# Cross-attention with top-half token selection, then a quantized convolutional feed-forward layer

A Trainium2 kernel in raw Bass, and a series of changes to it. Each change is traced through the code, then its result is given.

The kernel handles 32 batches as 8 groups of 4, and each engine runs its own instruction block over those groups. In the first stage PE projects the normalised input and the context, ACT and GpSimd split q and k into three BF16 parts, DVE picks the top half of the tokens by q norm, and SP stores the operands to DRAM scratch. In the second stage SP reloads them into three rotating sets of `qop`, `kop` and `vop`, and PE, DVE and ACT work through 16 units per group: scores, row maxima, exponentials and weighted sums in PSUM. The third stage computes the quantized convolutional feed-forward layer and SP stores the result. All order between engines, and between dependent DVE steps, comes from counted semaphore waits.

## The inputs

The reference program's inputs, by name, type and shape:

~~~text
x: float32 [32, 128, 128]
ctx_1024: float32 [32, 128, 128]
L0_xattn_Wq: float32 [128, 128]
L0_xattn_bq: float32 [128]
L0_xattn_Wk: float32 [128, 128]
L0_xattn_bk: float32 [128]
L0_xattn_Wv: float32 [128, 128]
L0_xattn_bv: float32 [128]
L0_xattn_Wo: float32 [128, 128]
L0_xattn_bo: float32 [128]
L0_ffn_w1: float32 [512, 128]
L0_ffn_conv_w: float32 [512, 1, 3]
L0_ffn_conv_b: float32 [512]
L0_ffn_w2: float32 [128, 512]
~~~

## The kernel

This version passes the check below.

~~~python
from contextlib import ExitStack
import concourse.bass as bass
from concourse import mybir
F32 = mybir.dt.float32
BF16 = mybir.dt.bfloat16
ALU = mybir.AluOpType
ACT = mybir.ActivationFunctionType
AX = mybir.AxisListType
ROUND = 1.5 * 2.0 ** 23
MASKED = -1.0e30
SMALLEST = 1e-5
EPS = 1e-5
def xattn_ffn_kernel(nc, x, ctx_in, Wq, bq, Wk, bk, Wv, bv, Wo, bo, w1, conv_w, conv_b, w2, out):
    B, T, D = x.shape
    H, DK = 16, 8
    HID = w1.shape[0]
    CT = HID // 128
    TAPS = conv_w.shape[2]
    G = 4
    NG = B // G
    GT = G * T
    GH = G * H
    NSEL = T // 2
    HP = H // 2
    PARTS = 3
    NPROD = 48
    KS = NPROD + 1
    KT = NPROD + 3
    VW = DK + 1
    UNITS = 16
    NBUF = 3
    SRING, TRING, PRING = 3, 2, 3
    SCALE = float(DK) ** -0.5
    LOADS = 15
    scr_q = nc.dram_tensor("scr_q", (NG, PARTS, D, GT), BF16).ap()
    scr_k = nc.dram_tensor("scr_k", (NG, PARTS, D, GT), BF16).ap()
    scr_v = nc.dram_tensor("scr_v", (NG, 128, GH * VW), F32).ap()
    scr_m = nc.dram_tensor("scr_m", (NG, GH, T), BF16).ap()
    x_g = x.rearrange("(g b) t d -> g t b d", b=G)
    ctx_g = ctx_in.rearrange("(g b) t d -> g t b d", b=G)
    out_g = out.rearrange("(g b) t d -> g t b d", b=G)
    with ExitStack() as ctx:
        def sb(name, shape, dt):
            return ctx.enter_context(nc.sbuf_tensor(name, shape, dt))
        def sem(name):
            return ctx.enter_context(nc.semaphore(name))
        bank = [ctx.enter_context(nc.psum_tensor(f"bank{i}", [128, 512], F32)) for i in range(8)]
        ident = sb("ident", [128, 128], F32)
        ones = sb("ones", [128, 128], F32)
        minus_half = sb("minus_half", [128, G], F32)
        wq_sb = sb("wq_sb", [D, D], F32)
        wk_sb = sb("wk_sb", [D, D], F32)
        wqp = sb("wqp", [D, D], F32)
        wkp = sb("wkp", [D, D], F32)
        wv_sb = sb("wv_sb", [D, D], F32)
        wo_sb = sb("wo_sb", [D, D], F32)
        bq_c = sb("bq_c", [D, 1], F32)
        bk_c = sb("bk_c", [D, 1], F32)
        bv_r = sb("bv_r", [128, D], F32)
        bo_r = sb("bo_r", [128, D], F32)
        w1_n = sb("w1_n", [128, CT, D], F32)
        w2_n = sb("w2_n", [128, HID], F32)
        cw = sb("cw", [128, CT, TAPS], F32)
        cb = sb("cb", [128, CT], F32)
        wabs = sb("wabs", [128, 2], F32)
        wsc = sb("wsc", [128, 2], F32)
        winv = sb("winv", [128, 2], F32)
        wtmp = sb("wtmp", [128, 512], F32)
        wtap = sb("wtap", [128, CT, TAPS, D], F32)
        w2t = sb("w2t", [128, CT, D], BF16)
        w1t = sb("w1t", [D, CT, TAPS, 128], F32)
        x_all = sb("x_all", [128, B * D], F32)
        mask_all = sb("mask_all", [128, B * H], F32)
        ctx_sb = sb("ctx_sb", [128, GT], F32)
        stats = sb("stats", [128, G, 6], F32)
        mv = sb("mv", [128, G, 2], F32)
        vare = sb("vare", [128, G], F32)
        rstd = sb("rstd", [128, G], F32)
        xn = sb("xn", [128, GT], F32)
        xT = sb("xT", [128, GT], F32)
        cT = sb("cT", [128, GT], F32)
        q32 = sb("q32", [128, GT], F32)
        k32 = sb("k32", [128, GT], F32)
        qr = sb("qr", [128, GT], F32)
        kr = sb("kr", [128, GT], F32)
        qp = sb("qp", [128, PARTS, GT], BF16)
        kp = sb("kp", [128, PARTS, GT], BF16)
        vx = sb("vx", [128, GH, VW], F32)
        sq = sb("sq", [128, GT], F32)
        norm2 = sb("norm2", [128, GH], F32)
        work = sb("work", [GH, T], F32)
        top8 = sb("top8", [GH, NSEL // 8, 8], F32)
        maskT = sb("maskT", [GH, T], F32)
        negmask = sb("negmask", [GH, T], BF16)
        qop = [sb(f"qop{i}", [128, HP, GT], BF16) for i in range(NBUF)]
        kop = [sb(f"kop{i}", [128, HP, GT], BF16) for i in range(NBUF)]
        vop = [sb(f"vop{i}", [128, GH, VW], F32) for i in range(NBUF)]
        negmax = [sb(f"negmax{i}", [128, H], F32) for i in range(2)]
        nmT = [sb(f"nmT{i}", [H, 2, T], BF16) for i in range(2)]
        probs = [sb(f"probs{i}", [128, 512], F32) for i in range(PRING)]
        ctxU = sb("ctxU", [128, 512], F32)
        rden = sb("rden", [128, H], F32)
        rmask = sb("rmask", [128, H], F32)
        ctxn = sb("ctxn", [128, H, DK], F32)
        ctxT = sb("ctxT", [128, T], F32)
        xn2 = sb("xn2", [128, G, D], F32)
        xr = sb("xr", [128, G, D], F32)
        amax = sb("amax", [128, G], F32)
        amaxc = sb("amaxc", [128, G], F32)
        arec = sb("arec", [128, G], F32)
        asc = sb("asc", [128, G], F32)
        ainv = sb("ainv", [128, G], F32)
        xqT = sb("xqT", [128, G, T + 2], F32)
        z = sb("z", [128, CT, GT], F32)
        zs = sb("zs", [128, CT, GT], F32)
        zi = sb("zi", [128, CT, GT], BF16)
        zmax = sb("zmax", [128, G], F32)
        zmaxc = sb("zmaxc", [128, G], F32)
        zrec = sb("zrec", [128, G], F32)
        zsc = sb("zsc", [128, G], F32)
        zinv = sb("zinv", [128, G], F32)
        zout = sb("zout", [128, G], F32)
        diag = sb("diag", [128, G, 128], F32)
        scb = sb("scb", [128, GT], F32)
        osb = sb("osb", [128, GT], F32)
        names = """spare wp_ok const_p w_in w2_in const_z const_i const_v w_step wabs_ps wtr_ps w_sb
            x_in ctx_in_s st_q st_k st_v st_m
            stat_step var_ok rstd_ok xn_ok xT_ps cT_ps xT_sb cT_sb q_ps k_ps v_ps q32_ok qhi_ok k32_ok khi_ok
            n_ps sq_ok norm_ok nT_ps work_ok top_step maskT_ok negm_ok m_ps mask_ok v_sb
            qr_ok kr_ok qmid_ok kmid_ok qlo_ok klo_ok xbo_ok
            s_done max_ok t_done exp_ok pv_unit pv_b cU_ok nat_ps att_step ctxn_ok cT2_ps cT2_sb proj_ps x1_ok
            nm_ps nm_hi nm_ok
            stat3 var3 rstd3 f_step xq_ok xqT_ps xqT_sb y_ps z_ok zt_ps zmax_ok diag_ok sc_ps scb_ok
            zs_ok zi_ok o_ps o_ok out_st""".split()
        S = {n: sem(n) for n in names}
        op_in = [sem(f"op_in{i}") for i in range(NBUF)]
        nm_in = [sem(f"nm_in{i}") for i in range(G)]
        def apart(eng, s, n):
            eng.wait_ge(s, n)
            eng.sem_inc(S["spare"], 1)
        def grp(t, g):
            return t[:, bass.ds(g * GT, GT)]
        block = ctx.enter_context(nc.Block())
        psX, psC, psQ, psK, psV, psN, psM, psW = bank
        sbank, tbank, pvbank, natbank, mbank = bank[0:3], bank[3:5], bank[5], bank[6], bank[7]
        ybank, ztbank, scbank, obank, xqbank = bank[0:2], bank[2:4], bank[4], bank[5], bank[6]
        @block.sync
        def _(sp):
            def load_x(g):
                sp.dma_start(grp(x_all, g).rearrange("p (b d) -> p b d", b=G), x_g[g]).then_inc(S["x_in"], 16)
            def load_ctx(g):
                sp.dma_start(ctx_sb[:, :].rearrange("p (b d) -> p b d", b=G), ctx_g[g]).then_inc(S["ctx_in_s"], 16)
            load_x(0)
            load_ctx(0)
            for dst, src in ((wq_sb, Wq), (wk_sb, Wk), (wv_sb, Wv), (wo_sb, Wo)):
                sp.dma_start(dst[:, :], src).then_inc(S["w_in"], 16)
            for dst, src in ((bq_c, bq), (bk_c, bk)):
                for h in range(2):
                    sp.dma_start(dst[64 * h:64 * h + 64, :],
                                 src.rearrange("(h k d a) -> h d k a", h=2, d=DK, a=1)[h],
                                 allow_slow_non_contiguous=True).then_inc(S["w_in"], 16)
            sp.dma_start(bv_r[:, :], bv.partition_broadcast(128)).then_inc(S["w_in"], 16)
            sp.dma_start(bo_r[:, :], bo.partition_broadcast(128)).then_inc(S["w_in"], 16)
            sp.dma_start(w1_n[:, :, :], w1.rearrange("(c p) d -> p c d", p=128)).then_inc(S["w2_in"], 16)
            sp.dma_start(w2_n[:, :], w2).then_inc(S["w2_in"], 16)
            sp.dma_start(cw[:, :, :], conv_w.rearrange("(c p) a k -> p c (a k)", p=128)).then_inc(S["w2_in"], 16)
            for c in range(CT):
                sp.dma_start(cb[:, c:c + 1], conv_b[c * 128:(c + 1) * 128].rearrange("(p a) -> p a", a=1))\
                    .then_inc(S["w2_in"], 16)
            def store(g):
                sp.wait_ge(S["qlo_ok"], g + 1)
                sp.wait_ge(S["qmid_ok"], g + 1)
                sp.wait_ge(S["qhi_ok"], g + 1)
                sp.dma_start(scr_q[g].rearrange("a p t -> p a t"), qp[:, :, :]).then_inc(S["st_q"], 16)
                sp.wait_ge(S["klo_ok"], g + 1)
                sp.wait_ge(S["kmid_ok"], g + 1)
                sp.wait_ge(S["khi_ok"], g + 1)
                sp.dma_start(scr_k[g].rearrange("a p t -> p a t"), kp[:, :, :]).then_inc(S["st_k"], 16)
                sp.wait_ge(S["v_sb"], g + 1)
                sp.dma_start(scr_v[g], vx[:, :, :].rearrange("p h c -> p (h c)")).then_inc(S["st_v"], 16)
                sp.wait_ge(S["negm_ok"], g + 1)
                sp.dma_start(scr_m[g], negmask[:, :]).then_inc(S["st_m"], 16)
            def stage1(g):
                sp.wait_ge(S["x_in"], g * 16)
                load_x(g)
                sp.wait_ge(S["ctx_in_s"], g * 16)
                sp.wait_ge(S["cT_ps"], g)
                load_ctx(g)
            stage1(1)
            store(0)
            with sp.Fori(2, NG) as g:
                stage1(g)
                store(g - 1)
            store(NG - 1)
            def load_ops(g, buf):
                for s in ("st_q", "st_k", "st_v", "st_m"):
                    sp.wait_ge(S[s], 16 * (g + 1))
                inc = op_in[buf]
                for half in range(2):
                    p0 = 64 * half
                    for dst, scr, is_k in ((qop[buf], scr_q, False), (kop[buf], scr_k, True)):
                        src = scr[g].rearrange("a (h d k) t -> h d a (k t)", h=2, d=DK)[half]
                        row = p0
                        for qpart, n in ((0, 3), (1, 2), (2, 1)):
                            if is_k:
                                s = src[:, 0:n]
                            else:
                                s = src[:, qpart:qpart + 1].broadcast_to([DK, n, HP * GT]) if n > 1 else src[:, qpart:qpart + 1]
                            sp.dma_start(dst[row:row + DK * n, :, :].rearrange("p k t -> p (k t)"), s).then_inc(inc, 16)
                            row += DK * n
                    sp.dma_start(kop[buf][p0 + NPROD:p0 + NPROD + 1, :, :].rearrange("p k (b t) -> p k b t", b=G),
                                 scr_m[g].rearrange("(b h k) t -> h k b t", b=G, h=2)[half:half + 1]).then_inc(inc, 16)
                sp.dma_start(vop[buf][:, :, :].rearrange("p h c -> p (h c)"), scr_v[g]).then_inc(inc, 16)
            def move_max(s, b, buf):
                sp.wait_ge(S["nm_ok"], 4 * s + b + 1)
                for half in range(2):
                    for part in range(2):
                        row = 64 * half + KS + part
                        sp.dma_start(qop[buf][row:row + 1, :, b * T:(b + 1) * T],
                                     nmT[b % 2][HP * half:HP * half + HP, part, :]).then_inc(nm_in[b], 16)
            sp.wait_ge(S["const_p"], 2 * NBUF)
            load_ops(0, 0)
            load_ops(1, 1)
            for b in range(3):
                move_max(0, b, 0)
            with sp.Fori(0, 2) as r:
                for j in range(NBUF):
                    s = 3 * r + 2 + j
                    sp.wait_ge(S["pv_unit"], UNITS * (s - 2))
                    load_ops(s, (2 + j) % NBUF)
                    move_max(s - 2, 3, j % NBUF)
                    for b in range(3):
                        move_max(s - 1, b, (1 + j) % NBUF)
            move_max(6, 3, 0)
            for b in range(4):
                move_max(7, b, 1)
            def store_out(g):
                sp.wait_ge(S["o_ok"], g + 1)
                sp.dma_start(out_g[g], osb[:, :].rearrange("p (b d) -> p b d", b=G)).then_inc(S["out_st"], 16)
            with sp.Fori(0, NG) as g:
                store_out(g)
            sp.wait_ge(S["out_st"], 16 * NG)
        @block.gpsimd
        def _(pool):
            pool.memset(ident[:, :], 0.0).then_inc(S["const_z"], 1)
            pool.wait_ge(S["const_z"], 1)
            pool.affine_select(out=ident[:, :], in_=ident[:, :], compare_op=ALU.not_equal, fill=1.0, base=0,
                               pattern=[[-1, 128]], channel_multiplier=1).then_inc(S["const_i"], 1)
            pool.memset(minus_half[:, :], -0.5).then_inc(S["const_z"], 1)
            pool.wait_ge(S["const_z"], 2)
            pool.wait_ge(S["w_in"], 16 * 10)
            def inv_std(ok_in, ok_out, n):
                pool.wait_ge(ok_in, n)
                pool.tensor_tensor(rstd[:, :], vare[:, :], minus_half[:, :], ALU.pow).then_inc(ok_out, 1)
            def split(g):
                for f, part, r, t in (("q", qp, qr, q32), ("k", kp, kr, k32)):
                    pool.wait_ge(S[f + "hi_ok"], g + 1)
                    pool.wait_ge(S[f + "32_ok"], g + 1)
                    if not (isinstance(g, int) and g < 1):
                        pool.wait_ge(S[f + "lo_ok"], g)
                    pool.tensor_tensor(r[:, :], t[:, :], part[:, 0, :], ALU.subtract).then_inc(S[f + "r_ok"], 1)
                for f, part, r in (("q", qp, qr), ("k", kp, kr)):
                    pool.wait_ge(S[f + "mid_ok"], g + 1)
                    pool.tensor_tensor(part[:, 2, :], r[:, :], part[:, 1, :], ALU.subtract).then_inc(S[f + "lo_ok"], 1)
            def add_bo(g):
                pool.wait_ge(S["xn_ok"], g + 1)
                xg = grp(x_all, g).rearrange("p (b d) -> p b d", b=G)
                pool.tensor_tensor(xg, xg, bo_r[:, :].unsqueeze(1).broadcast_to([128, G, D]), ALU.add).then_inc(S["xbo_ok"], 1)
            inv_std(S["var_ok"], S["rstd_ok"], 1)
            add_bo(0)
            split(0)
            inv_std(S["var_ok"], S["rstd_ok"], 2)
            for t in qop + kop:
                pool.memset(t[:, :, :], 1.0).then_inc(S["const_p"], 1)
            with pool.Fori(1, NG - 1) as g:
                add_bo(g)
                split(g)
                inv_std(S["var_ok"], S["rstd_ok"], g + 2)
            add_bo(NG - 1)
            split(NG - 1)
            def stage3(g):
                inv_std(S["var3"], S["rstd3"], g + 1)
                pool.wait_ge(S["scb_ok"], g + 1)
                pool.wait_ge(S["z_ok"], CT * (g + 1))
                for c in range(CT):
                    pool.tensor_tensor(zs[:, c, :], z[:, c, :], scb[:, :], ALU.mult).then_inc(S["zs_ok"], 1)
            stage3(0)
            with pool.Fori(1, NG) as g:
                pool.wait_ge(S["zi_ok"], g)
                stage3(g)
        @block.scalar
        def _(act):
            act.wait_ge(S["w_in"], 16 * 10)
            def parts(g, f, ps, t32, part, bias):
                act.wait_ge(S[f + "_ps"], g + 1)
                if not (isinstance(g, int) and g < 1):
                    act.wait_ge(S[f + "lo_ok"], g)
                    act.wait_ge(S["n_ps"], g)
                    act.wait_ge(S["st_" + f], 16 * g)
                act.activation(t32[:, :], ps[:, :], ACT.Identity, bias=bias[:, 0:1]).then_inc(S[f + "32_ok"], 1)
                act.activation(part[:, 0, :], ps[:, :], ACT.Identity, bias=bias[:, 0:1]).then_inc(S[f + "hi_ok"], 1)
            def stage1(g):
                act.wait_ge(S["xT_ps"], g + 1)
                act.activation(xT[:, :], psX[:, :], ACT.Copy).then_inc(S["xT_sb"], 1)
                act.wait_ge(S["cT_ps"], g + 1)
                if not (isinstance(g, int) and g < 1):
                    act.wait_ge(S["v_ps"], g)
                act.activation(cT[:, :], psC[:, :], ACT.Copy).then_inc(S["cT_sb"], 1)
                parts(g, "q", psQ, q32, qp, bq_c)
                parts(g, "k", psK, k32, kp, bk_c)
                act.wait_ge(S["n_ps"], g + 1)
                if not (isinstance(g, int) and g < 1):
                    act.wait_ge(S["norm_ok"], g)
                act.activation(sq[:, :], psN[:, :], ACT.Square).then_inc(S["sq_ok"], 1)
                for f, part, r in (("q", qp, qr), ("k", kp, kr)):
                    act.wait_ge(S[f + "r_ok"], g + 1)
                    act.activation(part[:, 1, :], r[:, :], ACT.Copy).then_inc(S[f + "mid_ok"], 1)
            stage1(0)
            with act.Fori(1, NG) as g:
                stage1(g)
            def attend(t, j):
                first = isinstance(t, int) and t == 0
                for n in range(UNITS):
                    N = UNITS * t + n
                    act.wait_ge(S["t_done"], N + 1)
                    if not (first and n < PRING):
                        act.wait_ge(S["pv_unit"], N - PRING + 1)
                    act.activation(probs[(UNITS * j + n) % PRING][:, :], tbank[n % TRING][:, :], ACT.Exp,
                                   scale=SCALE).then_inc(S["exp_ok"], 1)
                    beta = 4 * t + n // 4 - 1
                    if not (first and n < 4):
                        if n % 4 == 1:
                            context(beta)
                        if n % 4 == 3:
                            turned(beta)
            def context(beta):
                act.wait_ge(S["pv_unit"], 4 * (beta + 1))
                act.wait_ge(S["nat_ps"], beta)
                act.activation(ctxU[:, :], pvbank[:, :], ACT.Copy).then_inc(S["cU_ok"], 1)
            def turned(beta):
                act.wait_ge(S["cT2_ps"], beta + 1)
                act.wait_ge(S["proj_ps"], beta)
                act.activation(ctxT[:, :], mbank[:, 0:T], ACT.Copy).then_inc(S["cT2_sb"], 1)
            attend(0, 0)
            with act.Fori(0, 2) as r:
                for j in range(3):
                    attend(3 * r + 1 + j, (1 + j) % NBUF)
            attend(7, 1)
            context(4 * NG - 1)
            turned(4 * NG - 1)
            def stage3(g):
                act.wait_ge(S["xqT_ps"], g + 1)
                if not (isinstance(g, int) and g < 1):
                    act.wait_ge(S["y_ps"], CT * g)
                act.activation(xqT[:, :, 1:T + 1], xqbank[:, :].rearrange("p (b t) -> p b t", b=G),
                               ACT.Copy).then_inc(S["xqT_sb"], 1)
                for c in range(CT):
                    act.wait_ge(S["y_ps"], CT * g + c + 1)
                    if not (isinstance(g, int) and g < 1):
                        if c == 0:
                            act.wait_ge(S["zs_ok"], CT * g)
                            act.wait_ge(S["zt_ps"], G * g)
                    act.activation(z[:, c, :], ybank[c % 2][:, :], ACT.Silu, bias=cb[:, c:c + 1]).then_inc(S["z_ok"], 1)
                act.wait_ge(S["sc_ps"], g + 1)
                act.activation(scb[:, :], scbank[:, :], ACT.Copy).then_inc(S["scb_ok"], 1)
            act.wait_ge(S["w2_in"], 16 * (3 + CT))
            stage3(0)
            with act.Fori(1, NG) as g:
                stage3(g)
        @block.vector
        def _(dve):
            dve.memset(ones[:, :], 1.0).then_inc(S["const_v"], 1)
            dve.memset(vx[:, :, :], 1.0).then_inc(S["const_v"], 1)
            dve.memset(xqT[:, :, :], 0.0).then_inc(S["const_v"], 1)
            def stats_of(g, step, ok, count):
                for b in range(G):
                    dve.bn_stats(stats[:, b, :], x_all[:, bass.ds(g * GT + b * D, D)]).then_inc(step, 1)
                apart(dve, step, count * 2 * G + G)
                for b in range(G):
                    dve.bn_aggr(mv[:, b, :], stats[:, b, :]).then_inc(step, 1)
                dve.wait_ge(step, (count + 1) * 2 * G)
                dve.tensor_scalar(vare[:, :], mv[:, :, 1], EPS, None, ALU.add).then_inc(ok, 1)
            def normalise(g, dst):
                for b in range(G):
                    last = dve.tensor_scalar(dst[:, b * D:(b + 1) * D], x_all[:, bass.ds(g * GT + b * D, D)],
                                             mv[:, b, 0:1], rstd[:, b:b + 1], ALU.subtract, ALU.mult)
                return last
            def select(g):
                dve.wait_ge(S["nT_ps"], g + 1)
                dve.tensor_copy(work[:, :], psM[0:GH, 0:T]).then_inc(S["top_step"], 1)
                n = 2 * (NSEL // 8) + 1
                for i in range(NSEL // 8):
                    apart(dve, S["top_step"], n * g + 2 * i + 1)
                    dve.max(top8[:, i, :], work[:, :]).then_inc(S["top_step"], 1)
                    apart(dve, S["top_step"], n * g + 2 * i + 2)
                    dve.match_replace(work[:, :], top8[:, i, :], work[:, :], -1.0).then_inc(S["top_step"], 1)
                dve.wait_ge(S["top_step"], n * (g + 1))
                if not (isinstance(g, int) and g < 1):
                    dve.wait_ge(S["st_m"], 16 * g)
                dve.tensor_scalar(negmask[:, :], work[:, :], 0.0, MASKED, ALU.is_ge, ALU.mult).then_inc(S["negm_ok"], 1)
                dve.tensor_scalar(maskT[:, :], work[:, :], 0.0, None, ALU.is_lt).then_inc(S["maskT_ok"], 1)
            def keep_mask(g):
                dve.wait_ge(S["m_ps"], g + 1)
                dve.tensor_copy(mask_all[:, bass.ds(g * GH, GH)], psM[:, T:T + GH]).then_inc(S["mask_ok"], 1)
            def stage1(g, more):
                first = isinstance(g, int) and g < 1
                dve.wait_ge(S["rstd_ok"], g + 1)
                if not first:
                    dve.wait_ge(S["xT_ps"], g)
                normalise(g, xn).then_inc(S["xn_ok"], 1)
                dve.wait_ge(S["v_ps"], g + 1)
                if not first:
                    dve.wait_ge(S["st_v"], 16 * g)
                dve.tensor_tensor(vx[:, :, 0:DK].rearrange("p (b h) c -> p b h c", b=G),
                                  psV[:, :].rearrange("p (b h c) -> p b h c", b=G, c=DK),
                                  bv_r[:, :].rearrange("p (h c) -> p h c", c=DK).unsqueeze(1).broadcast_to([128, G, H, DK]),
                                  ALU.add).then_inc(S["v_sb"], 1)
                if not first:
                    select(g - 1)
                dve.wait_ge(S["sq_ok"], g + 1)
                dve.tensor_reduce(norm2[:, :], sq[:, :].rearrange("p (h d k) -> p h k d", d=DK, k=HP), AX.X, ALU.add).then_inc(S["norm_ok"], 1)
                if not first:
                    keep_mask(g - 1)
                if more:
                    dve.wait_ge(S["x_in"], 16 * (g + 2))
                    dve.wait_ge(S["xn_ok"], g + 1)
                    stats_of(g + 1, S["stat_step"], S["var_ok"], g + 1)
            dve.wait_ge(S["const_v"], 3)
            dve.wait_ge(S["x_in"], 16)
            stats_of(0, S["stat_step"], S["var_ok"], 0)
            dve.wait_ge(S["w_in"], 16 * 10)
            for dst, src in ((wqp, wq_sb), (wkp, wk_sb)):
                for h in range(2):
                    dve.tensor_copy(dst[:, 64 * h:64 * h + 64].rearrange("p (d k) -> p d k", d=DK),
                                    src[:, 64 * h:64 * h + 64].rearrange("p (k d) -> p d k", d=DK)).then_inc(S["wp_ok"], 1)
            stage1(0, True)
            wstep = [0]
            def chain(ins):
                wstep[0] += 1
                ins.then_inc(S["w_step"], 1)
                dve.wait_ge(S["w_step"], wstep[0])
            dve.wait_ge(S["w2_in"], 16 * (3 + CT))
            chain(dve.tensor_reduce(wabs[:, 0:1], w1_n[:, :, :], AX.XY, ALU.add, apply_absolute_value=True))
            chain(dve.tensor_reduce(wabs[:, 1:2], w2_n[:, :], AX.X, ALU.add, apply_absolute_value=True))
            dve.wait_ge(S["wabs_ps"], 1)
            chain(dve.tensor_scalar(wabs[:, :], psW[:, 0:2], 1.0 / (HID * D), SMALLEST, ALU.mult, ALU.max))
            chain(dve.reciprocal(wsc[:, :], wabs[:, :]))
            chain(dve.reciprocal(winv[:, :], wsc[:, :]))
            w1f = w1_n[:, :, :].rearrange("p c d -> p (c d)")
            for wf, k in ((w1f, 0), (w2_n[:, :], 1)):
                chain(dve.tensor_scalar(wtmp[:, :], wf, wsc[:, k:k + 1], ROUND, ALU.mult, ALU.add))
                chain(dve.tensor_scalar(wtmp[:, :], wtmp[:, :], ROUND, 1.0, ALU.subtract, ALU.min))
                chain(dve.tensor_scalar(wf, wtmp[:, :], -1.0, None, ALU.max))
            chain(dve.tensor_scalar(w1f, w1f, winv[:, 0:1], None, ALU.mult))
            for c in range(CT):
                for k in range(TAPS):
                    chain(dve.tensor_scalar(wtap[:, c, k, :], w1_n[:, c, :], cw[:, c, k:k + 1], None, ALU.mult))
            for i in range(4):
                dve.wait_ge(S["wtr_ps"], i + 1)
                if i < 3:
                    dve.tensor_copy(w1t[:, :, i, :], psW[:, :].rearrange("p (c k) -> p c k", c=CT)).then_inc(S["w_sb"], 1)
                else:
                    dve.tensor_copy(w2t[:, :, :], psW[:, :].rearrange("p (c k) -> p c k", c=CT)).then_inc(S["w_sb"], 1)
            with dve.Fori(1, NG - 1) as g:
                stage1(g, True)
            stage1(NG - 1, False)
            select(NG - 1)
            keep_mask(NG - 1)
            def maximum(s, j, n):
                N = UNITS * s + n
                dve.wait_ge(S["s_done"], N + 1)
                b, half, q4 = n // 4, n % 2, n % 4 // 2
                if n % 4 == 0 and not (isinstance(s, int) and s == 0 and n < 8):
                    dve.wait_ge(S["nm_ps"], 4 * s + b - 1)
                h0 = HP * half + 4 * q4
                dve.tensor_reduce(negmax[b % 2][:, h0:h0 + 4],
                                  sbank[(UNITS * j + n) % SRING][:, :].rearrange("p (h k) -> p h k", h=4),
                                  AX.X, ALU.max, negate=True).then_inc(S["max_ok"], 1)
            def split_max(sb_index, b):
                dve.wait_ge(S["nm_ps"], sb_index + 1)
                if b >= 2:
                    pass
                dve.tensor_copy(nmT[b % 2][:, 0, :], mbank[0:H, 0:T]).then_inc(S["nm_hi"], 1)
                dve.wait_ge(S["nm_hi"], sb_index + 1)
                dve.tensor_tensor(nmT[b % 2][:, 1, :], mbank[0:H, 0:T], nmT[b % 2][:, 0, :],
                                  ALU.subtract).then_inc(S["nm_ok"], 1)
            def weigh(beta):
                dve.wait_ge(S["nat_ps"], beta + 1)
                nat = natbank[:, :].rearrange("p (h r) -> p h r", r=32)
                dve.reciprocal(rden[:, :], nat[:, :, DK]).then_inc(S["att_step"], 1)
                dve.wait_ge(S["att_step"], 2 * beta + 1)
                dve.tensor_tensor(rmask[:, :], rden[:, :], mask_all[:, bass.ds(beta * H, H)], ALU.mult)\
                    .then_inc(S["att_step"], 1)
                dve.wait_ge(S["att_step"], 2 * beta + 2)
                dve.wait_ge(S["cT2_ps"], beta)
                dve.tensor_tensor(ctxn[:, :, :], nat[:, :, 0:DK], rmask[:, :].unsqueeze(2).broadcast_to([128, H, DK]),
                                  ALU.mult).then_inc(S["ctxn_ok"], 1)
            def residual(beta):
                dve.wait_ge(S["proj_ps"], beta + 1)
                xb = x_all[:, bass.ds(beta * D, D)]
                dve.tensor_tensor(xb, mbank[:, 0:D], xb, ALU.add).then_inc(S["x1_ok"], 1)
            def attend(s, sj, t):
                for n in range(UNITS):
                    if s is not None:
                        maximum(s, sj, n)
                    if n % 4 == 0:
                        if t is not None and not (isinstance(t, int) and t == 0 and n < 8):
                            residual(4 * t + n // 4 - 2)
                    if n % 4 == 2:
                        sbatch = (4 * s if s is not None else 4 * NG) + n // 4 - 1
                        b = (n // 4 - 1) % 4
                        if (s is not None or n == 2) and not (isinstance(s, int) and s == 0 and n < 4):
                            if not (isinstance(s, int) and (s == 0 and b < 2)):
                                prev = (b - 2) % 4
                                rounds = (s if s is not None else NG) - (1 if n < 4 else 0) - (1 if b < 2 else 0)
                                if not (isinstance(rounds, int) and rounds < 0):
                                    dve.wait_ge(nm_in[prev], 64 * (rounds + 1))
                            split_max(sbatch, b)
                        if t is not None and not (isinstance(t, int) and t == 0 and n < 4):
                            weigh(4 * t + n // 4 - 1)
            dve.memset(pvbank[:, :], 0.0).then_inc(S["const_v"], 1)
            dve.wait_ge(S["xbo_ok"], NG)
            attend(0, 0, None)
            attend(1, 1, 0)
            with dve.Fori(0, 2) as r:
                for j in range(3):
                    attend(3 * r + 2 + j, (2 + j) % NBUF, 3 * r + 1 + j)
            attend(None, None, 7)
            residual(4 * NG - 2)
            weigh(4 * NG - 1)
            residual(4 * NG - 1)
            def stage3(g):
                first = isinstance(g, int) and g < 1
                nf = 9 + 2 * G
                def f(k):
                    dve.wait_ge(S["f_step"], nf * g + k)
                if not first:
                    pass
                stats_of(g, S["stat3"], S["var3"], g)
                dve.wait_ge(S["rstd3"], g + 1)
                normalise(g, xn2[:, :, :].rearrange("p b d -> p (b d)")).then_inc(S["f_step"], 1)
                f(1)
                dve.tensor_reduce(amax[:, :], xn2[:, :, :], AX.X, ALU.max, apply_absolute_value=True).then_inc(S["f_step"], 1)
                f(2)
                dve.tensor_scalar(amaxc[:, :], amax[:, :], SMALLEST, None, ALU.max).then_inc(S["f_step"], 1)
                f(3)
                dve.reciprocal(arec[:, :], amaxc[:, :]).then_inc(S["f_step"], 1)
                f(4)
                dve.tensor_scalar(asc[:, :], arec[:, :], 127.0, None, ALU.mult).then_inc(S["f_step"], 1)
                f(5)
                dve.reciprocal(ainv[:, :], asc[:, :]).then_inc(S["f_step"], 1)
                for b in range(G):
                    dve.tensor_scalar(xr[:, b, :], xn2[:, b, :], asc[:, b:b + 1], ROUND, ALU.mult, ALU.add)\
                        .then_inc(S["f_step"], 1)
                f(6 + G)
                if not first:
                    dve.wait_ge(S["xqT_ps"], g)
                for b in range(G):
                    last = dve.tensor_scalar(xn[:, b * D:(b + 1) * D], xr[:, b, :], ROUND, ainv[:, b:b + 1],
                                             ALU.subtract, ALU.mult)
                last.then_inc(S["xq_ok"], 1)
                for b in range(G):
                    dve.wait_ge(S["zt_ps"], G * g + b + 1)
                    dve.tensor_reduce(zmax[:, b:b + 1], ztbank[b % 2][:, :], AX.X, ALU.max, apply_absolute_value=True)\
                        .then_inc(S["zmax_ok"], 1)
                dve.wait_ge(S["zmax_ok"], G * (g + 1))
                dve.tensor_scalar(zmaxc[:, :], zmax[:, :], SMALLEST, None, ALU.max).then_inc(S["f_step"], 1)
                f(7 + G)
                dve.reciprocal(zrec[:, :], zmaxc[:, :]).then_inc(S["f_step"], 1)
                f(8 + G)
                dve.tensor_scalar(zsc[:, :], zrec[:, :], 127.0, None, ALU.mult).then_inc(S["f_step"], 1)
                f(9 + G)
                for b in range(G):
                    last = dve.tensor_scalar(diag[:, b, :], ident[:, :], zsc[:, b:b + 1], None, ALU.mult)
                    last.then_inc(S["f_step"], 1)
                f(nf)
                dve.reciprocal(zinv[:, :], zsc[:, :]).then_inc(S["diag_ok"], 1)
                dve.wait_ge(S["diag_ok"], 2 * g + 1)
                dve.tensor_scalar(zout[:, :], zinv[:, :], winv[:, 1:2], None, ALU.mult).then_inc(S["diag_ok"], 1)
                if not first:
                    dve.wait_ge(S["o_ps"], g)
                for c in range(CT):
                    dve.wait_ge(S["zs_ok"], CT * g + c + 1)
                    last = dve.tensor_scalar(zi[:, c, :], zs[:, c, :], ROUND, ROUND, ALU.add, ALU.subtract)
                last.then_inc(S["zi_ok"], 1)
                dve.wait_ge(S["o_ps"], g + 1)
                if not first:
                    dve.wait_ge(S["out_st"], 16 * g)
                for b in range(G):
                    last = dve.scalar_tensor_tensor(out=osb[:, b * D:(b + 1) * D], in0=obank[:, b * D:(b + 1) * D],
                                                    scalar=zout[:, b:b + 1], in1=x_all[:, bass.ds(g * GT + b * D, D)],
                                                    op0=ALU.mult, op1=ALU.add)
                last.then_inc(S["o_ok"], 1)
            dve.wait_ge(S["x1_ok"], B)
            stage3(0)
            with dve.Fori(1, NG) as g:
                stage3(g)
        @block.tensor
        def _(pe):
            pe.wait_ge(S["const_i"], 1)
            pe.wait_ge(S["const_v"], 3)
            pe.wait_ge(S["w_in"], 16 * 10)
            def four(dst, src):
                for b in range(4):
                    last = pe.transpose(dst[:, b * 128:(b + 1) * 128], src(b), ident[:, :])
                return last
            def norms(g):
                if not (isinstance(g, int) and g < 1):
                    pe.wait_ge(S["mask_ok"], g)
                apart(pe, S["norm_ok"], g + 1)
                pe.transpose(psM[0:GH, 0:T], norm2[:, :], ident[:, :]).then_inc(S["nT_ps"], 1)
            def masks(g):
                apart(pe, S["maskT_ok"], g + 1)
                pe.transpose(psM[:, T:T + GH], maskT[:, :], ident[0:GH, 0:GH]).then_inc(S["m_ps"], 1)
            def stage1(g):
                first = isinstance(g, int) and g < 1
                if not first:
                    norms(g - 1)
                pe.wait_ge(S["xn_ok"], g + 1)
                four(psX, lambda b: xn[:, b * 128:(b + 1) * 128]).then_inc(S["xT_ps"], 1)
                pe.wait_ge(S["ctx_in_s"], 16 * (g + 1))
                four(psC, lambda b: ctx_sb[:, b * 128:(b + 1) * 128]).then_inc(S["cT_ps"], 1)
                pe.wait_ge(S["xT_sb"], g + 1)
                if not first:
                    pe.wait_ge(S["qhi_ok"], g)
                if first:
                    pe.wait_ge(S["wp_ok"], 4)
                pe.matmul(psQ[:, :], wqp[:, :], xT[:, :], start=True, stop=True).then_inc(S["q_ps"], 1)
                pe.wait_ge(S["cT_sb"], g + 1)
                if not first:
                    pe.wait_ge(S["khi_ok"], g)
                pe.matmul(psK[:, :], wkp[:, :], cT[:, :], start=True, stop=True).then_inc(S["k_ps"], 1)
                if not first:
                    pe.wait_ge(S["v_sb"], g)
                for b in range(G):
                    last = pe.matmul(psV[:, b * 128:(b + 1) * 128], cT[:, b * 128:(b + 1) * 128], wv_sb[:, :],
                                     start=True, stop=True)
                last.then_inc(S["v_ps"], 1)
                pe.wait_ge(S["q32_ok"], g + 1)
                if not first:
                    pe.wait_ge(S["sq_ok"], g)
                four(psN, lambda b: q32[:, b * 128:(b + 1) * 128]).then_inc(S["n_ps"], 1)
                if not first:
                    masks(g - 1)
            stage1(0)
            pe.wait_ge(S["w_step"], 2)
            pe.matmul(psW[:, 0:2], ones[:, :], wabs[:, :], start=True, stop=True).then_inc(S["wabs_ps"], 1)
            pe.wait_ge(S["w_step"], 12 + CT * TAPS)
            for i in range(4):
                if i:
                    pe.wait_ge(S["w_sb"], i)
                src = (lambda c: wtap[:, c, i, :]) if i < 3 else (lambda c: w2_n[:, c * 128:(c + 1) * 128])
                four(psW, src).then_inc(S["wtr_ps"], 1)
            with pe.Fori(1, NG) as g:
                stage1(g)
            norms(NG - 1)
            masks(NG - 1)
            pe.wait_ge(S["w_sb"], 4)
            pe.wait_ge(S["mask_ok"], NG)
            pe.wait_ge(S["sq_ok"], NG)
            pe.wait_ge(S["khi_ok"], NG)
            pe.wait_ge(S["v_sb"], NG)
            pe.wait_ge(S["const_v"], 4)
            def s_unit(s, j, n):
                b, half, q4 = n // 4, n % 2, n % 4 // 2
                N = UNITS * s + n
                if not (isinstance(s, int) and s == 0 and n < SRING):
                    pe.wait_ge(S["max_ok"], N - SRING + 1)
                p0 = 64 * half
                dst = sbank[(UNITS * j + n) % SRING]
                for i in range(4):
                    k = 4 * q4 + i
                    yield pe.matmul(dst[:, i * T:(i + 1) * T], qop[j][p0:p0 + KS, k, b * T:(b + 1) * T],
                                    kop[j][p0:p0 + KS, k, b * T:(b + 1) * T], start=True, stop=True)
            def t_unit(t, j, n):
                b, half, q4 = n // 4, (n + 1) % 2, n % 4 // 2
                N = UNITS * t + n
                if not (isinstance(t, int) and t == 0 and n < TRING):
                    pe.wait_ge(S["exp_ok"], N - TRING + 1)
                if n % 4 == 0:
                    pe.wait_ge(nm_in[b], 64 * (t + 1))
                p0 = 64 * half
                for i in range(4):
                    k = 4 * q4 + i
                    yield pe.matmul(tbank[n % TRING][:, i * T:(i + 1) * T], kop[j][p0:p0 + KT, k, b * T:(b + 1) * T],
                                    qop[j][p0:p0 + KT, k, b * T:(b + 1) * T], start=True, stop=True)
            def pv_of(t, j, n):
                b, half, q4 = n // 4, (n + 1) % 2, n % 4 // 2
                pe.wait_ge(S["exp_ok"], UNITS * t + n + 1)
                if n % 4 == 0 and not (isinstance(t, int) and t == 0 and n == 0):
                    pe.wait_ge(S["cU_ok"], 4 * t + b)
                w = 2 * half + q4
                for i in range(4):
                    h = HP * half + 4 * q4 + i
                    last = pe.matmul(pvbank[32 * i:32 * i + VW, w * T:(w + 1) * T], vop[j][:, b * H + h, :],
                                     probs[(UNITS * j + n) % PRING][:, i * T:(i + 1) * T], start=True, stop=True)
                last.then_inc(S["pv_unit"], 1)
            def natural(beta):
                pe.wait_ge(S["cU_ok"], beta + 1)
                pe.wait_ge(S["ctxn_ok"], beta)
                four(natbank, lambda w: ctxU[:, w * T:(w + 1) * T]).then_inc(S["nat_ps"], 1)
            def turn_max(sbatch, b):
                pe.wait_ge(S["max_ok"], 4 * (sbatch + 1))
                pe.transpose(mbank[0:H, 0:T], negmax[b % 2][:, :], ident[:, :]).then_inc(S["nm_ps"], 1)
            def turn_ctx(beta):
                pe.wait_ge(S["ctxn_ok"], beta + 1)
                pe.transpose(mbank[:, 0:T], ctxn[:, :, :].rearrange("p h d -> p (h d)"), ident[:, :])\
                    .then_inc(S["cT2_ps"], 1)
            def project(beta):
                pe.wait_ge(S["cT2_sb"], beta + 1)
                pe.matmul(mbank[:, 0:D], ctxT[:, :], wo_sb[:, :], start=True, stop=True).then_inc(S["proj_ps"], 1)
            def attend(s, sj, t, tj):
                tfirst = t is None or (isinstance(t, int) and t == 0)
                if s is not None:
                    if isinstance(s, int):
                        loads = s // NBUF
                    else:
                        loads = s_loads(s, sj)
                    pe.wait_ge(op_in[sj], 16 * LOADS * (loads + 1))
                for n in range(UNITS):
                    su = s_unit(s, sj, n) if s is not None else None
                    tu = t_unit(t, tj, n) if t is not None else None
                    for i in range(4):
                        if su is not None:
                            ms = next(su)
                        if tu is not None:
                            mt = next(tu)
                    if su is not None:
                        ms.then_inc(S["s_done"], 1)
                    if tu is not None:
                        mt.then_inc(S["t_done"], 1)
                        if n > 0:
                            pv_of(t, tj, n - 1)
                        elif not tfirst:
                            pv_of(t - 1, (tj - 1) % NBUF, UNITS - 1)
                    if n % 4 == 0 and t is not None and not (tfirst and n < 8):
                        project(4 * t + n // 4 - 2)
                    if n % 4 == 1:
                        if t is not None and not (tfirst and n < 4):
                            natural(4 * t + n // 4 - 1)
                        sbatch = (4 * s if s is not None else 4 * NG) + n // 4 - 1
                        if (s is not None or n == 1) and not (isinstance(s, int) and s == 0 and n < 4):
                            if t is not None and not (tfirst and n < 8):
                                pe.wait_ge(S["x1_ok"], 4 * t + n // 4 - 1)
                            elif not (isinstance(s, int) and s == 0 and n == 5):
                                pe.wait_ge(S["nm_ok"], sbatch)
                            turn_max(sbatch, (n // 4 - 1) % 4)
                    if n % 4 == 3 and t is not None and not (tfirst and n < 4):
                        if s is not None:
                            pe.wait_ge(S["nm_ok"], 4 * s + n // 4)
                        elif n == 3:
                            pe.wait_ge(S["nm_ok"], 4 * NG)
                        else:
                            pe.wait_ge(S["x1_ok"], 4 * t + n // 4 - 1)
                        turn_ctx(4 * t + n // 4 - 1)
            pe.wait_ge(S["const_v"], 3)
            attend(0, 0, None, None)
            attend(1, 1, 0, 0)
            with pe.Fori(0, 2) as r:
                s_loads = lambda s, sj: r + (1 if sj != 2 else 0)
                for j in range(3):
                    attend(3 * r + 2 + j, (2 + j) % NBUF, 3 * r + 1 + j, (1 + j) % NBUF)
            attend(None, None, 7, 1)
            pv_of(7, 1, UNITS - 1)
            project(4 * NG - 2)
            natural(4 * NG - 1)
            pe.wait_ge(S["x1_ok"], 4 * NG - 1)
            turn_ctx(4 * NG - 1)
            project(4 * NG - 1)
            pe.wait_ge(S["max_ok"], UNITS * NG)
            pe.wait_ge(S["exp_ok"], UNITS * NG)
            pe.wait_ge(S["x1_ok"], 4 * NG)
            pe.wait_ge(S["ctxn_ok"], 4 * NG)
            def stage3(g):
                first = isinstance(g, int) and g < 1
                pe.wait_ge(S["xq_ok"], g + 1)
                four(xqbank, lambda b: xn[:, b * 128:(b + 1) * 128]).then_inc(S["xqT_ps"], 1)
                pe.wait_ge(S["xqT_sb"], g + 1)
                for c in range(CT):
                    if not (first and c < 2):
                        pe.wait_ge(S["z_ok"], CT * g + c - 1)
                    for k in range(TAPS):
                        last = pe.matmul(ybank[c % 2][:, :], w1t[:, c, k, :], xqT[:, :, k:k + T],
                                         start=(k == 0), stop=(k == TAPS - 1))
                    last.then_inc(S["y_ps"], 1)
                pe.wait_ge(S["z_ok"], CT * (g + 1))
                for b in range(G):
                    if not (first and b < 2):
                        pe.wait_ge(S["zmax_ok"], G * g + b - 1)
                    four(ztbank[b % 2], lambda c: z[:, c, b * T:(b + 1) * T]).then_inc(S["zt_ps"], 1)
                pe.wait_ge(S["f_step"], (9 + 2 * G) * (g + 1))
                for b in range(G):
                    last = pe.matmul(scbank[:, b * T:(b + 1) * T], ones[:, :], diag[:, b, :], start=True, stop=True)
                last.then_inc(S["sc_ps"], 1)
                pe.wait_ge(S["zi_ok"], g + 1)
                if not first:
                    pe.wait_ge(S["o_ok"], g)
                for b in range(G):
                    for c in range(CT):
                        last = pe.matmul(obank[:, b * D:(b + 1) * D], zi[:, c, b * T:(b + 1) * T], w2t[:, c, :],
                                         start=(c == 0), stop=(c == CT - 1))
                last.then_inc(S["o_ps"], 1)
            stage3(0)
            with pe.Fori(1, NG) as g:
                stage3(g)
_INS = ["x", "ctx_1024", "L0_xattn_Wq", "L0_xattn_bq", "L0_xattn_Wk", "L0_xattn_bk", "L0_xattn_Wv", "L0_xattn_bv",
        "L0_xattn_Wo", "L0_xattn_bo", "L0_ffn_w1", "L0_ffn_conv_w", "L0_ffn_conv_b", "L0_ffn_w2"]
def kernel(**inputs):
    import numpy as _np
    import concourse.bacc as _bacc
    from concourse import mybir as _mybir
    from concourse.bass_utils import run_bass_kernel_spmd as _run
    nc = _bacc.Bacc("TRN2", target_bir_lowering=False, num_devices=1)
    arrays, args = {}, []
    for name in _INS:
        a = _np.ascontiguousarray(inputs[name])
        arrays[f"in_{name}_dram"] = a
        args.append(nc.dram_tensor(f"in_{name}_dram", a.shape, _mybir.dt.from_np(a.dtype), kind="ExternalInput").ap())
    args.append(nc.dram_tensor("out_0_dram", inputs["x"].shape, _mybir.dt.float32, kind="ExternalOutput").ap())
    xattn_ffn_kernel(nc, *args)
    r = _run(nc, [arrays], core_ids=[0])
    return r.results[0]["out_0_dram"]
~~~

## The check

Each version is built for the chip and then run in the instruction-level simulator with its race detector on. The run must end, and the outputs must be finite and agree with the reference within bounds. A version can fail by a data race (a PSUM bank conflict among them), a semaphore race, a deadlock, NaN or inf, wrong values, a read of memory that it has not written, or a refusal by the build. The simulator fills memory that was never written with NaN and refuses most reads of bytes that still belong to an earlier tile.

## Change 1, to the kernel above

~~~diff
--- before.py
+++ after.py
@@ -123,7 +123,7 @@
         diag = sb("diag", [128, G, 128], F32)
         scb = sb("scb", [128, GT], F32)
         osb = sb("osb", [128, GT], F32)
-        names = """spare wp_ok const_p w_in w2_in const_z const_i const_v w_step wabs_ps wtr_ps w_sb
+        names = """wp_ok const_p w_in w2_in const_z const_i const_v w_step wabs_ps wtr_ps w_sb
             x_in ctx_in_s st_q st_k st_v st_m
             stat_step var_ok rstd_ok xn_ok xT_ps cT_ps xT_sb cT_sb q_ps k_ps v_ps q32_ok qhi_ok k32_ok khi_ok
             n_ps sq_ok norm_ok nT_ps work_ok top_step maskT_ok negm_ok m_ps mask_ok v_sb
@@ -135,9 +135,6 @@
         S = {n: sem(n) for n in names}
         op_in = [sem(f"op_in{i}") for i in range(NBUF)]
         nm_in = [sem(f"nm_in{i}") for i in range(G)]
-        def apart(eng, s, n):
-            eng.wait_ge(s, n)
-            eng.sem_inc(S["spare"], 1)
         def grp(t, g):
             return t[:, bass.ds(g * GT, GT)]
         block = ctx.enter_context(nc.Block())
@@ -157,8 +154,7 @@
             for dst, src in ((bq_c, bq), (bk_c, bk)):
                 for h in range(2):
                     sp.dma_start(dst[64 * h:64 * h + 64, :],
-                                 src.rearrange("(h k d a) -> h d k a", h=2, d=DK, a=1)[h],
-                                 allow_slow_non_contiguous=True).then_inc(S["w_in"], 16)
+                                 src.rearrange("(h k d a) -> h d k a", h=2, d=DK, a=1)[h]).then_inc(S["w_in"], 16)
             sp.dma_start(bv_r[:, :], bv.partition_broadcast(128)).then_inc(S["w_in"], 16)
             sp.dma_start(bo_r[:, :], bo.partition_broadcast(128)).then_inc(S["w_in"], 16)
             sp.dma_start(w1_n[:, :, :], w1.rearrange("(c p) d -> p c d", p=128)).then_inc(S["w2_in"], 16)
@@ -375,8 +371,8 @@
             def stats_of(g, step, ok, count):
                 for b in range(G):
                     dve.bn_stats(stats[:, b, :], x_all[:, bass.ds(g * GT + b * D, D)]).then_inc(step, 1)
-                apart(dve, step, count * 2 * G + G)
-                for b in range(G):
+                for b in range(G):
+                    dve.wait_ge(step, count * 2 * G + b + 1)
                     dve.bn_aggr(mv[:, b, :], stats[:, b, :]).then_inc(step, 1)
                 dve.wait_ge(step, (count + 1) * 2 * G)
                 dve.tensor_scalar(vare[:, :], mv[:, :, 1], EPS, None, ALU.add).then_inc(ok, 1)
@@ -390,9 +386,9 @@
                 dve.tensor_copy(work[:, :], psM[0:GH, 0:T]).then_inc(S["top_step"], 1)
                 n = 2 * (NSEL // 8) + 1
                 for i in range(NSEL // 8):
-                    apart(dve, S["top_step"], n * g + 2 * i + 1)
+                    dve.wait_ge(S["top_step"], n * g + 2 * i + 1)
                     dve.max(top8[:, i, :], work[:, :]).then_inc(S["top_step"], 1)
-                    apart(dve, S["top_step"], n * g + 2 * i + 2)
+                    dve.wait_ge(S["top_step"], n * g + 2 * i + 2)
                     dve.match_replace(work[:, :], top8[:, i, :], work[:, :], -1.0).then_inc(S["top_step"], 1)
                 dve.wait_ge(S["top_step"], n * (g + 1))
                 if not (isinstance(g, int) and g < 1):
@@ -605,12 +601,12 @@
                     last = pe.transpose(dst[:, b * 128:(b + 1) * 128], src(b), ident[:, :])
                 return last
             def norms(g):
+                pe.wait_ge(S["norm_ok"], g + 1)
                 if not (isinstance(g, int) and g < 1):
                     pe.wait_ge(S["mask_ok"], g)
-                apart(pe, S["norm_ok"], g + 1)
                 pe.transpose(psM[0:GH, 0:T], norm2[:, :], ident[:, :]).then_inc(S["nT_ps"], 1)
             def masks(g):
-                apart(pe, S["maskT_ok"], g + 1)
+                pe.wait_ge(S["maskT_ok"], g + 1)
                 pe.transpose(psM[:, T:T + GH], maskT[:, :], ident[0:GH, 0:GH]).then_inc(S["m_ps"], 1)
             def stage1(g):
                 first = isinstance(g, int) and g < 1
~~~

The change deletes `apart` and `spare`, puts plain waits in their place (one per `bn_aggr` in `stats_of`, and ahead of `mask_ok` in `norms`), and drops `allow_slow_non_contiguous` from the bias loads. Two things are to be checked: whether the build accepts the `bq_c` and `bk_c` loads without the flag, and whether each `bn_aggr` starts only after its own `stats[:, b, :]` has landed.

`src.rearrange("(h k d a) -> h d k a", h=2, d=DK, a=1)[h]` splits 128 elements with `k` and `d` both 8. One load therefore reads `d` with step 1 and count 8, `k` with step 8 and count 8, and `a` with count 1. An `a` of one element lengthens no run, so the innermost dimension that moves steps by 8 elements. The DMA page of the Trainium skill says that a strided last dim lowers to one descriptor per element, here 64 per load. `allow_slow_non_contiguous=True` was the line's permission for that. The `cb` loads also end in `a=1` without a flag, but their `p` steps by 1. The first `bq_c` load is refused.

In `stats_of` a call adds 8 to `step`, four from `bn_stats` and then four from `bn_aggr`. VectorE's queue is strict FIFO and every `bn_aggr` stands behind all four `bn_stats`, so `count * 2 * G + b + 1` covers `stats[:, b, :]`. These waits hold, but the `sync` block stands ahead of the vector block and the build ends there.

Verdict: the build refuses it.

Result: the version was refused by the build.

~~~text
ValueError: Your last dimension for in_L0_xattn_bq_dram ap.ap=[[1, 8], [8, 8]] isn't contiguous! This results in O(n) DMAs for 1 element each. Fix or silence with `dma_start(..., allow_slow_non_contiguous=True)` or `with nc.allow_non_contiguous_dma(reason=...)`, which add [1, 1] padding
  line 816, in kernel: xattn_ffn_kernel(nc, *args)
  line 144, in xattn_ffn_kernel: @block.sync
  line 156, in _: sp.dma_start(dst[64 * h:64 * h + 64, :],
~~~

## Change 2, to the kernel above

This one passes the check and is taken as given; a later change starts from it.

~~~diff
--- before.py
+++ after.py
@@ -123,7 +123,7 @@
         diag = sb("diag", [128, G, 128], F32)
         scb = sb("scb", [128, GT], F32)
         osb = sb("osb", [128, GT], F32)
-        names = """spare wp_ok const_p w_in w2_in const_z const_i const_v w_step wabs_ps wtr_ps w_sb
+        names = """ops_free spare wp_ok const_p w_in w2_in const_z const_i const_v w_step wabs_ps wtr_ps w_sb
             x_in ctx_in_s st_q st_k st_v st_m
             stat_step var_ok rstd_ok xn_ok xT_ps cT_ps xT_sb cT_sb q_ps k_ps v_ps q32_ok qhi_ok k32_ok khi_ok
             n_ps sq_ok norm_ok nT_ps work_ok top_step maskT_ok negm_ok m_ps mask_ok v_sb
@@ -223,6 +223,7 @@
             load_ops(1, 1)
             for b in range(3):
                 move_max(0, b, 0)
+            sp.sem_inc(S["ops_free"], 1)
             with sp.Fori(0, 2) as r:
                 for j in range(NBUF):
                     s = 3 * r + 2 + j
@@ -331,6 +332,8 @@
                     if not (first and n < 4):
                         if n % 4 == 1:
                             context(beta)
+                        if n == 1:
+                            act.sem_inc(S["ops_free"], 1)
                         if n % 4 == 3:
                             turned(beta)
             def context(beta):
~~~

## Change 3, on top of change 2

~~~diff
--- before.py
+++ after.py
@@ -227,7 +227,7 @@
             with sp.Fori(0, 2) as r:
                 for j in range(NBUF):
                     s = 3 * r + 2 + j
-                    sp.wait_ge(S["pv_unit"], UNITS * (s - 2))
+                    sp.wait_ge(S["ops_free"], s - 1)
                     load_ops(s, (2 + j) % NBUF)
                     move_max(s - 2, 3, j % NBUF)
                     for b in range(3):
~~~

Before `load_ops(s, ...)` in its loop, SP now waits for `ops_free` to reach `s - 1` instead of for `pv_unit` to reach `UNITS * (s - 2)`. Two things are to be checked: whether ACT's `sem_inc` on `ops_free` can take effect only after the `pv_unit` wait in `context` has passed, and whether `s - 1` implies that all reads of the refilled `qop`, `kop` and `vop` are done.

ACT adds to `ops_free` once in each `attend` with t = 1 to 7, behind `context(beta)` with beta = 4t − 1. `context` begins with `act.wait_ge(S["pv_unit"], 4 * (beta + 1))`, a count of 16t. The PSUM page of the Trainium skill puts semaphore operations on the engine's own sequencer and says that matmuls complete in program order. The increment at t therefore follows `pv_unit` reaching 16t. It may overtake the copy into `ctxU`, but `load_ops` touches neither `ctxU` nor `pvbank`.

SP's own increment stands ahead of its loop, so `s - 1` means s − 2 increments from ACT and `pv_unit` at 16(s − 2): all 16 units of groups 0 to s − 3. Buffer s % 3 last held group s − 3. Its readers are the matmuls of `s_unit`, `t_unit` and `pv_of`, and the last `pv_of` of that group stands behind the others. For s = 2 the buffer is unread and SP's 1 suffices.

ACT's increment at t = s − 2 needs from SP only loads up to group s − 1 and `move_max` calls up to b = 0 of group s − 2, which `t_unit` awaits on `nm_in[0]` at n = 0. All of these are issued ahead of this wait, so no circle closes.

Verdict: it passes the check.

Result: the version passed the check.

## Change 4, to the kernel above

~~~diff
--- before.py
+++ after.py
@@ -157,8 +157,7 @@
             for dst, src in ((bq_c, bq), (bk_c, bk)):
                 for h in range(2):
                     sp.dma_start(dst[64 * h:64 * h + 64, :],
-                                 src.rearrange("(h k d a) -> h d k a", h=2, d=DK, a=1)[h],
-                                 allow_slow_non_contiguous=True).then_inc(S["w_in"], 16)
+                                 src.rearrange("(h k d a) -> h d k a", h=2, d=DK, a=1)[h]).then_inc(S["w_in"], 16)
             sp.dma_start(bv_r[:, :], bv.partition_broadcast(128)).then_inc(S["w_in"], 16)
             sp.dma_start(bo_r[:, :], bo.partition_broadcast(128)).then_inc(S["w_in"], 16)
             sp.dma_start(w1_n[:, :, :], w1.rearrange("(c p) d -> p c d", p=128)).then_inc(S["w2_in"], 16)
~~~

The four DMAs that load `bq` and `bk` into `bq_c` and `bk_c` no longer pass `allow_slow_non_contiguous=True`. Two things are to be checked: whether the build accepts the rearranged source, with its trailing `a` dimension of size 1, without that flag, and whether each load still fills the same 64 rows and adds 16 to `w_in`.

Each source is `src.rearrange("(h k d a) -> h d k a", h=2, d=DK, a=1)[h]`, a view of 64 of the 128 bias elements. Its dimensions are `d` with step 1 and count 8, `k` with step 8 and count 8, and `a` with count 1. A dimension of one element joins nothing to its neighbour, so the last dimension that moves is `k`, and consecutive elements lie 8 apart. The DMA page of the Trainium skill states that such a last dim lowers to one descriptor per element: 64 single-element runs in every load. The `cb` loads end in `a=1` too and need no flag, because their remaining dimension `p` has step 1. Here the flag was the only thing that admitted the pattern, and the build refuses the first `bq_c` load.

The destination is still `dst[64 * h:64 * h + 64, :]`, 64 rows against 8 × 8 source elements, and `.then_inc(S["w_in"], 16)` remains. Four weights, four bias halves, `bv_r` and `bo_r` make the `16 * 10` that the other engines await. Rows and counts are right, yet no kernel is produced to use them.

Verdict: the build refuses it.

Result: the version was refused by the build.

~~~text
ValueError: Your last dimension for in_L0_xattn_bq_dram ap.ap=[[1, 8], [8, 8]] isn't contiguous! This results in O(n) DMAs for 1 element each. Fix or silence with `dma_start(..., allow_slow_non_contiguous=True)` or `with nc.allow_non_contiguous_dma(reason=...)`, which add [1, 1] padding
  line 819, in kernel: xattn_ffn_kernel(nc, *args)
  line 147, in xattn_ffn_kernel: @block.sync
  line 159, in _: sp.dma_start(dst[64 * h:64 * h + 64, :],
~~~
